# A change to a kernel

A Trainium2 kernel in Tile. Each change is traced through the code before it is run; then its result is given, and at the end why.

## The inputs

From the reference program:

~~~python
kernel_name = 'mk_conv_seq_d1_conv_nhwc128_f3ea0d'
~~~

The reference program's inputs, by name, type and shape:

~~~text
x: float32 [2, 256, 128, 128]
L0_conv_ln_t_w: float32 [128]
L0_conv_ln_t_b: float32 [128]
L0_conv_t_wi: float32 [384, 128]
L0_conv_t_bi: float32 [384]
L0_conv_t_wo: float32 [128, 128]
L0_conv_t_bo: float32 [128]
L0_conv_ln_f_w: float32 [128]
L0_conv_ln_f_b: float32 [128]
L0_conv_f_wi: float32 [384, 128]
L0_conv_f_bi: float32 [384]
L0_conv_f_wo: float32 [128, 128]
L0_conv_f_bo: float32 [128]
L0_conv_ln_n_w: float32 [128]
L0_conv_ln_n_b: float32 [128]
L0_conv_w1: float32 [512, 128]
L0_conv_b1: float32 [512]
L0_conv_w2: float32 [128, 512]
L0_conv_b2: float32 [128]
~~~

## The kernel

This version passes the check below.

~~~python
import math
from contextlib import ExitStack
from functools import partial
import concourse.bass as bass
import concourse.tile as tile
from concourse import mybir
from concourse.masks import make_identity
from concourse._compat import with_exitstack
F32 = mybir.dt.float32
BF16 = mybir.dt.bfloat16
I32 = mybir.dt.int32
AF = mybir.ActivationFunctionType
ALU = mybir.AluOpType
AX = mybir.AxisListType
PSUM = bass.MemoryType.PSUM
DRAM = bass.MemoryType.DRAM
P = 128
H = 4
D = 32
BAND = 16
EPS = 1e-5
NEG = -1e38
NT = 4
GA = 8
GB = 16
RUN = 32
SAFE = 30.0
LARGE = 1e20
EXP_SET = "natural_log_exp_and_others"
class Consts:
    pass
def load_constants(ctx, tc, x, t_wiT, t_woT, f_wiT, f_woT, w1T, w2T, cols, rows):
    nc = tc.nc
    B, T, FB, C = x.shape
    k = Consts()
    k.NI = w1T.shape[1] // P
    const = ctx.enter_context(tc.tile_pool(name="const", bufs=1))
    k.const = const
    k.cols = const.tile([P, 16], F32, name="cols_sb")
    nc.sync.dma_start(k.cols, cols)
    k.rows = const.tile([P, 3, C], F32, name="rows_sb")
    for i in range(3):
        nc.sync.dma_start(k.rows[:, i, :], rows[i : i + 1, :].partition_broadcast(P).squeeze(1))
    k.x0 = const.tile([P, NT, NT, C], F32, name="x0")
    for i in range(NT):
        f = i // (T // P) * NT
        nc.sync.dma_start(k.x0[rows_of(i)], BoundedPath.of_times(x[0], i, slice(f, f + NT)))
    def weight(src, n, name):
        t = const.tile([P, n], F32, name=name)
        nc.scalar.dma_start(t, src)
        return t
    k.wiT = (weight(t_wiT, 3 * C, "t_wiT_sb"), weight(f_wiT, 3 * C, "f_wiT_sb"))
    k.woT = (weight(t_woT, C, "t_woT_sb"), weight(f_woT, C, "f_woT_sb"))
    k.w1T = weight(w1T, k.NI * P, "w1T_sb")
    k.w2T = const.tile([P, k.NI, C], F32, name="w2T_sb")
    nc.scalar.dma_start(k.w2T, w2T.rearrange("(j p) c -> p j c", p=P))
    k.ident = const.tile([P, P], F32, name="ident")
    make_identity(nc, k.ident)
    k.mhalf = const.tile([P, NT], F32, name="mhalf")
    nc.vector.memset(k.mhalf, -0.5)
    dram = ctx.enter_context(tc.tile_pool(name="dram", bufs=1, space=DRAM))
    k.x1 = [dram.tile([T, FB, C], F32, name=f"x1_{b}") for b in range(B)]
    return k
def shifted_path(tc, k, x, out):
    nc = tc.nc
    B, T, FB, C = x.shape
    NI = k.NI
    NC_T = T // P
    scale = 1.0 / math.sqrt(D)
    with ExitStack() as ctx:
        gconst = ctx.enter_context(tc.tile_pool(name="gconst", bufs=1))
        xpool = ctx.enter_context(tc.tile_pool(name="gx", bufs=3))
        work = ctx.enter_context(tc.tile_pool(name="gwork", bufs=3))
        small = ctx.enter_context(tc.tile_pool(name="gsmall", bufs=6))
        ps_s = ctx.enter_context(tc.tile_pool(name="gps_s", bufs=2, space=PSUM))
        ps = ctx.enter_context(tc.tile_pool(name="gps", bufs=4, space=PSUM))
        ident_b = gconst.tile([P, P], BF16, name="ident_b")
        nc.vector.tensor_copy(ident_b, k.ident)
        mask_t = gconst.tile([P, 3, P], BF16, name="mask_t")
        nc.gpsimd.memset(mask_t, 0.0)
        for n in (0, 2):
            nc.gpsimd.affine_select(
                out=mask_t[:, n, :], in_=mask_t[:, n, :], compare_op=ALU.is_ge, fill=NEG, base=0,
                pattern=[[-1, P]], channel_multiplier=1,
            )
        mask_f = gconst.tile([P, NT, P], BF16, name="mask_f")
        nc.gpsimd.memset(mask_f, 0.0)
        for s in (1, -1):
            nc.gpsimd.affine_select(
                out=mask_f, in_=mask_f, compare_op=ALU.is_ge, fill=NEG, base=BAND,
                pattern=[[0, NT], [-s, P]], channel_multiplier=s,
            )
        bqs = []
        for i in (2, 7):
            t = gconst.tile([P, 1], F32, name=f"bqs{i}")
            nc.vector.tensor_scalar_mul(t, k.cols[:, i : i + 1], scale)
            bqs.append(t)
        def col(i):
            return k.cols[:, i : i + 1]
        def norm_transposed(src, w_col, b_col):
            stats = small.tile([P, NT, 6], F32, name="stats")
            mv = small.tile([P, NT, 2], F32, name="mv")
            for i in range(NT):
                nc.vector.bn_stats(stats[:, i, :], src(i))
                nc.vector.bn_aggr(mv[:, i, :], stats[:, i, :])
            rstd = small.tile([P, NT], F32, name="rstd")
            nc.gpsimd.tensor_scalar(rstd, mv[:, :, 1], EPS, None, ALU.add)
            nc.gpsimd.tensor_tensor(rstd, rstd, k.mhalf, ALU.pow)
            xh = work.tile([P, NT, C], F32, name="xh")
            xp = ps.tile([P, NT * P], F32, name="xp", tag="ps")
            for i in range(NT):
                nc.vector.tensor_scalar(
                    xh[:, i, :], src(i), mv[:, i, 0:1], rstd[:, i : i + 1], ALU.subtract, ALU.mult
                )
                nc.tensor.transpose(xp[:, i * P : (i + 1) * P], xh[:, i, :], k.ident)
            xnT = work.tile([P, NT * P], F32, name="xnT")
            nc.scalar.activation(xnT, xp, AF.Identity, bias=col(b_col), scale=col(w_col))
            return xnT
        def attention(src, dst, which, banks, mask, exp_after):
            c0 = 5 * which
            xnT = norm_transposed(src, c0, c0 + 1)
            wi, wo = k.wiT[which], k.woT[which]
            qp = ps.tile([P, NT * P], F32, name="qp", tag="ps")
            nc.tensor.matmul(qp, wi[:, 0:C], xnT, start=True, stop=True)
            qT = work.tile([P, NT * P], F32, name="qT")
            nc.scalar.activation(qT, qp, AF.Identity, bias=bqs[which], scale=scale)
            kp = ps.tile([P, NT * P], F32, name="kp", tag="ps")
            nc.tensor.matmul(kp, wi[:, C : 2 * C], xnT, start=True, stop=True)
            kT = work.tile([P, NT * P], F32, name="kT")
            nc.scalar.activation(kT, kp, AF.Identity, bias=col(c0 + 3), scale=1.0)
            vp = ps.tile([P, NT, C], F32, name="vp", tag="ps")
            for i in range(NT):
                nc.tensor.matmul(
                    vp[:, i], xnT[:, i * P : (i + 1) * P], wi[:, 2 * C : 3 * C], start=True, stop=True
                )
            v = work.tile([P, NT, C], F32, name="v")
            nc.vector.tensor_copy(v, vp)
            pT = {}
            for bi, (rows_, _) in enumerate(banks):
                nb = sum(len(ks) for _, _, ks in rows_)
                nr = len(rows_)
                for hp in range(H // 2):
                    sp = ps_s.tile([P, 2, 512], F32, name="sp")
                    for j in range(2):
                        nc.tensor.matmul(
                            sp[:, j, 0 : nb * P], ident_b, mask.rearrange("p a b -> p (a b)"),
                            start=True, stop=False,
                        )
                    for ri, (qi, n, ks) in enumerate(rows_):
                        for j in range(2):
                            r = slice((2 * hp + j) * D, (2 * hp + j + 1) * D)
                            nc.tensor.matmul(
                                sp[:, j, n * P : (n + len(ks)) * P],
                                qT[r, qi * P : (qi + 1) * P],
                                kT[r, ks[0] * P : (ks[-1] + 1) * P],
                                start=False, stop=(ri == nr - 1),
                            )
                    nmax = small.tile([P, 2, nr], F32, name="nmax")
                    if nr == nb:
                        nc.vector.tensor_reduce(
                            nmax, sp[:, :, 0 : nb * P].rearrange("p j (n k) -> p j n k", k=P),
                            AX.X, ALU.max, negate=True,
                        )
                    else:
                        for ri, (_, n, ks) in enumerate(rows_):
                            nc.vector.tensor_reduce(
                                nmax[:, :, ri : ri + 1], sp[:, :, n * P : (n + len(ks)) * P],
                                AX.X, ALU.max, negate=True,
                            )
                    p = work.tile([P, 2, nb * P], F32, name="p", tag="p")
                    rsum = small.tile([P, 2, nr], F32, name="rsum")
                    for j in range(2):
                        for ri, (_, n, ks) in enumerate(rows_):
                            e = nc.scalar.activation(
                                p[:, j, n * P : (n + len(ks)) * P],
                                sp[:, j, n * P : (n + len(ks)) * P],
                                AF.Exp, bias=nmax[:, j, ri : ri + 1], scale=1.0,
                                accum_out=rsum[:, j, ri : ri + 1],
                            )
                            order_act(e, exp_after)
                            last_exp[0] = e.ins
                    nc.vector.reciprocal(rsum, rsum)
                    if nr == nb:
                        pv = p.rearrange("p j (n k) -> p (j n) k", k=P)
                        nc.gpsimd.tensor_tensor(
                            pv, pv,
                            rsum.rearrange("p j n -> p (j n)").unsqueeze(2).to_broadcast([P, 2 * nb, P]),
                            ALU.mult,
                        )
                    else:
                        for ri, (_, n, ks) in enumerate(rows_):
                            pv = p[:, :, n * P : (n + len(ks)) * P]
                            nc.gpsimd.tensor_tensor(
                                pv, pv, rsum[:, :, ri : ri + 1].to_broadcast([P, 2, len(ks) * P]),
                                ALU.mult,
                            )
                    for j in range(2):
                        tp = ps.tile([P, 512], F32, name="tp", tag="ps")
                        for n in range(nb):
                            nc.tensor.transpose(
                                tp[:, n * P : (n + 1) * P], p[:, j, n * P : (n + 1) * P], k.ident
                            )
                        t = work.tile([P, nb * P], F32, name="pT", tag="pT", bufs=6)
                        if j == 0:
                            nc.vector.tensor_copy(t, tp[:, 0 : nb * P])
                        else:
                            nc.scalar.copy(t, tp[:, 0 : nb * P])
                        pT[bi, 2 * hp + j] = t
            op = ps.tile([P, NT * P], F32, name="op", tag="ps")
            for bi, (_, cols_) in enumerate(banks):
                for c, (ki, n, m, qi) in enumerate(cols_):
                    first = c == 0 or qi >= cols_[c - 1][3] + cols_[c - 1][2]
                    last = c == len(cols_) - 1 or cols_[c + 1][3] >= qi + m
                    for h in range(H):
                        r = slice(h * D, (h + 1) * D)
                        nc.tensor.matmul(
                            op[r, qi * P : (qi + m) * P], v[:, ki, r], pT[bi, h][:, n * P : (n + m) * P],
                            start=first, stop=last,
                        )
            oT = work.tile([P, NT * P], F32, name="oT")
            nc.scalar.activation(oT, op, AF.Identity, bias=col(c0 + 4), scale=1.0)
            yp = ps.tile([P, NT, C], F32, name="yp", tag="ps")
            for i in range(NT):
                nc.tensor.matmul(yp[:, i], oT[:, i * P : (i + 1) * P], wo, start=True, stop=True)
            nc.vector.tensor_tensor(dst, yp, dst, ALU.add)
        last_exp = [None]
        last_gelu = [None]
        def order_act(ins, after):
            if after is not None:
                tc.add_manual_dep(
                    ins.ins, after.name,
                    mybir.DependencyInfo(mybir.DependencyClass.NoSync, mybir.DependencyReason.DATA),
                    reason="activation tables",
                )
        seq_per = NT // NC_T
        banks_t = []
        for s in range(seq_per):
            a = s * NC_T
            banks_t.append(([(a, 0, [a]), (a + 1, 1, [a, a + 1])], [(a, 0, 2, a), (a + 1, 2, 1, a + 1)]))
        for b in range(B):
            xv = x[b].rearrange("(o p) f c -> p o f c", p=P)
            x1v = k.x1[b].rearrange("(o p) f c -> p o f c", p=P)
            for f0 in range(0, FB, GA):
                xt = xpool.tile([P, GA, NC_T, C], F32, name="xt", tag="x")
                for o in range(NC_T):
                    nc.sync.dma_start(xt[:, :, o, :], xv[:, o, f0 : f0 + GA, :])
                for g in range(0, GA, seq_per):
                    cur = xt[:, g : g + seq_per].rearrange("p f o c -> p (f o) c")
                    rd = work.tile([P, NT, C], F32, name="rd")
                    nc.gpsimd.tensor_tensor(
                        rd, cur, k.rows[:, 0:1, :].to_broadcast([P, NT, C]), ALU.add
                    )
                    attention(lambda i: cur[:, i, :], rd, 0, banks_t, mask_t, None)
                    for o in range(NC_T):
                        nc.sync.dma_start(
                            x1v[:, o, f0 + g : f0 + g + seq_per, :],
                            rd.rearrange("p (f o) c -> p f o c", o=NC_T)[:, :, o, :],
                        )
        banks_f = [([(i, i, [i]) for i in range(NT)], [(i, i, 1, i) for i in range(NT)])]
        for b in range(B):
            x1v = k.x1[b].rearrange("t f c -> f t c")
            outv = out[b].rearrange("t f c -> f t c")
            for t0 in range(0, T, GB):
                xt = xpool.tile([P, GB, C], F32, name="xb", tag="x")
                nc.sync.dma_start(xt, x1v[:, t0 : t0 + GB, :])
                x2 = xpool.tile([P, GB, C], F32, name="x2", tag="x2", bufs=2)
                nc.gpsimd.tensor_tensor(
                    x2, xt, k.rows[:, 1:2, :].to_broadcast([P, GB, C]), ALU.add
                )
                after = last_gelu[0]
                for g in range(0, GB, NT):
                    attention(
                        lambda i: xt[:, g + i, :], x2[:, g : g + NT, :], 1, banks_f, mask_f, after
                    )
                after = last_exp[0]
                for g in range(0, GB, NT):
                    cur = x2[:, g : g + NT, :]
                    xnT = norm_transposed(lambda i: cur[:, i, :], 10, 11)
                    hT = work.tile([P, NI, NT * P], F32, name="hT", bufs=2)
                    for j in range(NI):
                        hp_ = ps.tile([P, NT * P], F32, name="hp", tag="ps")
                        nc.tensor.matmul(hp_, k.w1T[:, j * P : (j + 1) * P], xnT, start=True, stop=True)
                        e = nc.scalar.activation(hT[:, j, :], hp_, AF.Gelu, bias=col(12 + j), scale=1.0)
                        order_act(e, after)
                        last_gelu[0] = e.ins
                    res = work.tile([P, NT, C], F32, name="res")
                    nc.gpsimd.tensor_tensor(
                        res, cur, k.rows[:, 2:3, :].to_broadcast([P, NT, C]), ALU.add
                    )
                    zp = ps.tile([P, NT, C], F32, name="zp", tag="ps")
                    for i in range(NT):
                        for j in range(NI):
                            nc.tensor.matmul(
                                zp[:, i], hT[:, j, i * P : (i + 1) * P], k.w2T[:, j, :],
                                start=(j == 0), stop=(j == NI - 1),
                            )
                    nc.vector.tensor_tensor(res, zp, res, ALU.add)
                    nc.sync.dma_start(outv[:, t0 + g : t0 + g + NT, :], res)
def fold(tc, k):
    nc = tc.nc
    const = k.const
    C = P
    scale = 1.0 / math.sqrt(D)
    tensor, vector, scalar = InOrder(tc, nc.tensor), InOrder(tc, nc.vector), InOrder(tc, nc.scalar)
    def col(i):
        return k.cols[:, i : i + 1]
    k.ones = const.tile([P, P], F32, name="ones")
    nc.vector.memset(k.ones, 1.0)
    k.wf, k.bq = [], []
    tests = const.tile([P, 6], F32, name="tests")
    with tc.tile_pool(name="foldp", bufs=2) as fp, tc.tile_pool(name="foldps", bufs=1, space=PSUM) as pp:
        scalar.preload_act_table_set(EXP_SET)
        bp = pp.tile([P, 2], F32, name="bp")
        for a in range(2):
            tensor.matmul(bp[:, a : a + 1], k.wiT[a][:, 0:C], col(5 * a + 1), start=True, stop=True)
        for a in range(2):
            c0 = 5 * a
            wf = const.tile([P, 3 * C], F32, name=f"wf{a}")
            vector.tensor_scalar(wf[:, 0:C], k.wiT[a][:, 0:C], col(c0), scale, ALU.mult, ALU.mult)
            vector.tensor_scalar(wf[:, C : 3 * C], k.wiT[a][:, C : 3 * C], col(c0), None, ALU.mult)
            bq = const.tile([P, 1], F32, name=f"bq{a}")
            vector.tensor_scalar(bq, bp[:, a : a + 1], col(c0 + 2), scale, ALU.add, ALU.mult)
            k.wf.append(wf)
            k.bq.append(bq)
        brs = []
        for a in range(2):
            brp = pp.tile([1, P], F32, name=f"brp{a}")
            tensor.matmul(brp, k.bq[a], k.ident, start=True, stop=True)
            br = fp.tile([1, P], F32, name="br")
            scalar.copy(br, brp)
            brs.append(br)
        for a in range(2):
            wf, wo = k.wf[a], k.woT[a]
            br = brs[a]
            gk = pp.tile([P, P], F32, name="gk", tag=f"gk{a}")
            tensor.matmul(gk, wf[:, C : 2 * C], wf[:, C : 2 * C], start=True, stop=True)
            gq = pp.tile([P, P], F32, name="gq", tag=f"gq{a}")
            tensor.matmul(gq, wf[:, 0:C], wf[:, 0:C], start=True, stop=False)
            tensor.matmul(gq, br, br, start=False, stop=True)
            gs = fp.tile([P, P], F32, name="gs")
            scalar.copy(gs, gk)
            vector.tensor_tensor(gs, gq, gs, ALU.mult)
            for h in range(H):
                r = rows_of(h)
                vector.tensor_reduce(tests[r, 3 * a : 3 * a + 1], gs[r, r], AX.X, ALU.add)
            for j, w in ((1, wf[:, 2 * C : 3 * C]), (2, wo)):
                sq = fp.tile([P, P], F32, name="sq")
                scalar.activation(sq, w, AF.Square, accum_out=tests[:, 3 * a + j : 3 * a + j + 1])
        tp = pp.tile([P, 6], F32, name="tp")
        tensor.matmul(tp, k.ones, tests, start=True, stop=True)
        ok = fp.tile([P, 6], F32, name="ok")
        for a in range(2):
            vector.tensor_scalar(
                ok[:, 3 * a : 3 * a + 1], tp[:, 3 * a : 3 * a + 1], SAFE * SAFE / (C * (C + 1)), None, ALU.is_le
            )
            vector.tensor_scalar(
                ok[:, 3 * a + 1 : 3 * a + 3], tp[:, 3 * a + 1 : 3 * a + 3], LARGE, None, ALU.is_le
            )
        allok = fp.tile([P, 1], F32, name="allok")
        vector.tensor_reduce(allok, ok, AX.X, ALU.min)
        flag = const.tile([P, 1], I32, name="flag")
        vector.tensor_copy(flag, allok)
    return nc.values_load(flag[0:1, 0:1], min_val=0, max_val=1)
def by_rows(t):
    return t.rearrange("p (t i q) -> p i t q", i=NT, q=D)
def by_tile(t):
    return t.rearrange("p (i t q) -> p i t q", i=NT, q=D)
class Group:
    def __init__(self, path, src, dst, before=None, store=None):
        self.path, self.src, self.dst = path, src, dst
        self.before, self.store = before, store
    def load(self):
        if self.before is not None:
            self.before()
    def bias(self):
        pass
    def statistics(self):
        path, vector = self.path, self.path.vector
        self.mv = path.small.tile([P, NT, 2], F32, name="mv", bufs=16)
        stats = path.small.tile([P, NT, 6], F32, name="stats")
        for i in range(NT):
            vector.bn_stats(stats[:, i, :], self.src()[:, i, :])
        for i in range(NT):
            vector.bn_aggr(self.mv[:, i, :], stats[:, i, :])
    def root(self):
        path, gpsimd = self.path, self.path.gpsimd
        self.rstd = path.small.tile([P, NT], F32, name="rstd", bufs=16)
        gpsimd.tensor_scalar(self.rstd, self.mv[:, :, 1], EPS, None, ALU.add)
        gpsimd.tensor_tensor(self.rstd, self.rstd, path.k.mhalf, ALU.pow)
    def root_by_scalar(self):
        path = self.path
        ln = path.small.tile([P, NT], F32, name="lnv")
        path.scalar.activation(ln, self.mv[:, :, 1], AF.Ln, bias=path.eps)
        self.root0 = path.small.tile([P, NT], F32, name="root0")
        path.scalar.activation(self.root0, ln, AF.Exp, scale=-0.5)
    def refine(self):
        path, vector, y = self.path, self.path.vector, self.root0
        t = path.small.tile([P, NT], F32, name="vy")
        vector.scalar_tensor_tensor(t, self.mv[:, :, 1], EPS, y, ALU.add, ALU.mult)
        vector.scalar_tensor_tensor(t, t, -0.5, y, ALU.mult, ALU.mult)
        self.rstd = path.small.tile([P, NT], F32, name="rstd", bufs=16)
        vector.scalar_tensor_tensor(self.rstd, t, 1.5, y, ALU.add, ALU.mult)
    def normalize(self):
        path, vector = self.path, self.path.vector
        row = D + 1
        run = 5 * row
        xh = path.work.tile([P, NT * run], F32, name="xh", bufs=2)
        self.xh = xh.rearrange("p (t c w) -> p c t w", t=NT, w=row)[:, 0:H, :, 0:D]
        for i in range(NT):
            a = i == NT - 1
            to = i * run - a * row
            vector.tensor_scalar(
                xh[:, to : to + run].rearrange("p (c w) -> p c w", w=row)[:, :, 0:D], self.src(i, a * D),
                self.mv[:, i, 0:1], self.rstd[:, i : i + 1], ALU.subtract, ALU.mult,
            )
    def turn(self):
        path = self.path
        z = path.work.tile([P, H, P], F32, name="z", bufs=2)
        path.vector.transpose(
            z.rearrange("p c (t q) -> p c t q", q=D), self.xh
        )
        self.turned = path.dram.tile([H, D, NT, P], F32, name="turned")
        for i in range(NT):
            path.sync.dma_start(self.turned[:, :, i, :].rearrange("c a x -> a c x"), z[rows_of(i)])
    def fetch(self):
        path = self.path
        self.xnT = path.work.tile([P, NT * P], F32, name="xnT")
        path.sync.dma_start(self.xnT, self.turned.rearrange("c a i x -> (c a) (i x)"))
    def first_half(self):
        pass
    def first_function(self):
        pass
    def first_mask(self):
        pass
    def second_half(self):
        pass
    def second_function(self):
        pass
    def second_mask(self):
        pass
    def queries_keys(self):
        pass
    def take_query(self):
        pass
    def take_key(self):
        pass
    def values(self):
        pass
    def take_values(self):
        pass
    def weigh(self):
        pass
    def invert(self):
        pass
    def divide(self):
        pass
    def output(self):
        pass
    def finish(self):
        pass
class Attention(Group):
    which = None
    place = {}
    def bias(self):
        self.path.gpsimd.tensor_tensor(
            self.dst(), self.src(), self.path.k.orow[self.which].unsqueeze(1).to_broadcast([P, NT, P]), ALU.add
        )
    def queries_keys(self):
        path = self.path
        wf = path.k.wf[self.which]
        self.qp = path.bank([P, NT * P], "qp", self.place.get("qp", path.held.pop("qp", None)))
        product(path, self.qp, wf[:, 0:P], self.xnT)
        self.kp = path.bank([P, NT * P], "kp", self.place.get("kp"))
        product(path, self.kp, wf[:, P : 2 * P], self.xnT)
    def take_query(self):
        path = self.path
        self.qT = path.work.tile([P, NT * P], F32, name="qT")
        path.scalar.activation(self.qT, self.qp, AF.Identity, bias=path.k.bq[self.which], scale=1.0)
    def take_key(self):
        path = self.path
        self.kT = path.work.tile([P, NT * P], F32, name="kT")
        path.scalar.copy(self.kT, self.kp)
    def values(self):
        path = self.path
        wv = path.k.wf[self.which][:, 2 * P : 3 * P]
        self.vp = path.bank([P, NT, P], "vp", self.place.get("vp"))
        for i in range(NT):
            product(path, self.vp[:, i], self.xnT[:, i * P : (i + 1) * P], wv)
    def take_values(self):
        path = self.path
        self.v = path.work.tile([P, NT, P], F32, name="v", bufs=4)
        path.scalar.copy(self.v, self.vp)
    def invert(self):
        path = self.path
        ln = path.work.tile([P, NT * P], F32, name="ln", bufs=2)
        path.scalar.activation(ln, self.rp, AF.Ln)
        self.r0 = path.work.tile([P, NT * P], F32, name="r0", bufs=2)
        path.scalar.activation(self.r0, ln, AF.Exp, scale=-1.0)
    def invert_exactly(self):
        self.r0 = None
        self.r = self.path.work.tile([P, NT * P], F32, name="ln", bufs=2)
        self.path.vector.reciprocal(self.r, self.rp)
    def divide(self):
        path, vector = self.path, self.path.vector
        if self.r0 is None:
            self.oT = path.work.tile([P, NT * P], F32, name="oT", bufs=2)
            u = path.work.tile([P, NT * P], F32, name="u", bufs=2)
            vector.tensor_tensor(by_rows(u), by_tile(self.op), by_tile(self.r), ALU.mult)
            vector.tensor_scalar(self.oT, u, -1.0, None, ALU.mult)
            return
        vector.tensor_tensor(self.rp, self.rp, self.r0, ALU.mult)
        u = path.work.tile([P, NT * P], F32, name="u", bufs=2)
        vector.scalar_tensor_tensor(u, self.rp, 2.0, self.r0, ALU.subtract, ALU.mult)
        self.oT = path.work.tile([P, NT * P], F32, name="oT", bufs=2)
        vector.tensor_tensor(by_rows(self.oT), by_tile(self.op), by_tile(u), ALU.mult)
    def output(self):
        path = self.path
        self.yp = path.bank([P, NT, P], "yp", self.place.get("yp", path.held.pop("yp", None)))
        for i in range(NT):
            product(path, self.yp[:, i], self.oT[:, i * P : (i + 1) * P], path.k.wn[self.which])
    def finish(self):
        self.path.vector.tensor_tensor(self.dst(), self.yp, self.dst(), ALU.add)
        if self.store is not None:
            self.store()
def rows_of(h):
    return slice(h * D, (h + 1) * D)
def product(path, out, weights, x):
    if not path.by_columns:
        path.tensor.matmul(out, weights, x, start=True, stop=True)
        return
    for c in range(P // D):
        path.tensor.matmul(out[rows_of(c)], weights[:, rows_of(c)], x, start=True, stop=True)
class OverTime(Attention):
    which = 0
    early, late = (1, 2), (0, 3)
    def first_tiles(self):
        path = self.path
        self.p0 = path.work.tile([P, 2, H, 2 * P], F32, name="p0", tag="p", bufs=3)
        self.s0 = {h: path.bank([P, 2, 2 * P], "sp", path.banks[f"a{h}"]) for h in range(H)}
    def second_tiles(self):
        path = self.path
        self.p1 = path.work.tile([P, 2, H, 2, P], F32, name="p1", tag="h", bufs=2)
        self.s1 = {h: path.bank([P, 2, P], "sp", path.banks[f"b{h}"]) for h in range(H)}
    def first_scores(self, h, s):
        r, a = rows_of(h), 2 * s * P
        self.path.tensor.matmul(
            self.s0[h][:, s], self.kT[r, a : a + P], self.qT[r, a : a + 2 * P], start=True, stop=True
        )
    def second_scores(self, h, s):
        r, a = rows_of(h), (2 * s + 1) * P
        self.path.tensor.matmul(
            self.s1[h][:, s], self.kT[r, a : a + P], self.qT[r, a : a + P], start=True, stop=True
        )
    def first_weights(self, heads):
        for h in heads:
            self.path.scalar.activation(self.p0[:, :, h], self.s0[h], AF.Exp)
    def second_weights(self, heads):
        for h in heads:
            self.path.scalar.activation(self.p1[:, :, h, 0], self.s1[h], AF.Exp)
    def mask(self, blk):
        path = self.path
        path.gpsimd.affine_select(
            out=blk, in_=blk, compare_op=ALU.is_ge, fill=path.zero, base=0,
            pattern=[[0, 2], [0, H], [1, P]], channel_multiplier=-1,
        )
    def mask_first(self):
        self.mask(self.p0[:, :, :, 0:P])
    def mask_second(self):
        self.mask(self.p1[:, :, :, 0])
    def add(self, s):
        self.path.gpsimd.tensor_tensor(self.p1[:, s, :, 1], self.p1[:, s, :, 0], self.p0[:, s, :, P : 2 * P], ALU.add)
    def weigh(self):
        path, v = self.path, self.v
        rp = path.bank([P, 2, 2, P], "rp", self.place.get("rp"))
        for n in range(2):
            for h in range(H):
                w = self.p1[:, :, h, 1] if n else self.p0[:, :, h, 0:P]
                path.tensor.matmul(rp[rows_of(h), :, n], path.k.ones[:, 0:D], w, start=True, stop=True)
        op = path.bank([P, 2, 2 * P], "op", self.place.get("op"))
        for s in range(2):
            for h in range(H):
                r = rows_of(h)
                path.tensor.matmul(op[r, s, :], v[:, 2 * s, r], self.p0[:, s, h], start=True, stop=False)
            for h in range(H):
                r = rows_of(h)
                path.tensor.matmul(
                    op[r, s, P : 2 * P], v[:, 2 * s + 1, r], self.p1[:, s, h, 0], start=False, stop=True
                )
        self.op = op.rearrange("p s q -> p (s q)")
        self.rp = rp.rearrange("p s n q -> p (s n q)")
def time_scores(old, new):
    if new is not None:
        new.first_tiles()
    if old is not None:
        old.second_tiles()
    for h, second, s in (
        (0, 1, 0), (1, 0, 0), (2, 0, 0), (3, 1, 0), (0, 1, 1), (3, 1, 1), (0, 0, 0), (3, 0, 0),
        (1, 0, 1), (2, 0, 1), (0, 0, 1), (3, 0, 1), (1, 1, 0), (2, 1, 0), (1, 1, 1), (2, 1, 1),
    ):
        if second and old is not None:
            old.second_scores(h, s)
        if not second and new is not None:
            new.first_scores(h, s)
class OverBands(Attention):
    which = 1
    by_vector = 1
    def scores(self, heads):
        path = self.path
        self.sp = {h: path.bank([P, NT * P], "sp") for h in heads}
        for i in range(NT):
            c = slice(i * P, (i + 1) * P)
            for h in heads:
                r = rows_of(h)
                path.tensor.matmul(self.sp[h][:, c], self.kT[r, c], self.qT[r, c], start=True, stop=True)
    def first_function(self):
        path = self.path
        for h in range(H - self.by_vector, H):
            sp = self.sp[h].rearrange("p (i q) -> p i q", i=NT)
            path.vector.tensor_tensor(sp, sp, path.band.unsqueeze(1).to_broadcast([P, NT, P]), ALU.add)
        for h in range(H):
            path.scalar.activation(self.p[:, h].rearrange("p i q -> p (i q)"), self.sp[h], AF.Exp)
    def first_mask(self):
        path = self.path
        for h in range(H - self.by_vector):
            blk = self.p[:, h]
            for s in (1, -1):
                path.gpsimd.affine_select(
                    out=blk, in_=blk, compare_op=ALU.is_ge, fill=path.zero, base=BAND,
                    pattern=[[0, NT], [-s, P]], channel_multiplier=s,
                )
    def first_half(self):
        self.p = self.path.work.tile([P, H, NT, P], F32, name="pf", tag="p", bufs=3)
        self.scores(range(H))
    def weigh(self):
        path = self.path
        path.held = dict(yp=path.turn_of_bank(), qp=path.turn_of_bank())
        self.rp = path.bank([P, NT * P], "rp")
        for h in range(H):
            path.tensor.matmul(
                self.rp[rows_of(h), :], path.k.ones[:, 0:D], self.p[:, h].rearrange("p i q -> p (i q)"),
                start=True, stop=True,
            )
        self.op = path.bank([P, NT * P], "op")
        for i in range(NT):
            c = slice(i * P, (i + 1) * P)
            for h in range(H):
                r = rows_of(h)
                path.tensor.matmul(self.op[r, c], self.v[:, i, r], self.p[:, h, i, :], start=True, stop=True)
class FeedForward(Group):
    def bias(self):
        path = self.path
        path.gpsimd.tensor_tensor(
            self.dst(), self.src(), path.k.rows[:, 2:3, :].to_broadcast([P, NT, P]), ALU.add
        )
    def hidden(self, js):
        path = self.path
        for j in js:
            self.hp[j] = path.bank([P, NT * P], "hp")
            path.tensor.matmul(self.hp[j], path.k.w1f[:, j * P : (j + 1) * P], self.xnT, start=True, stop=True)
    def gelus(self, js):
        path = self.path
        for j in js:
            path.scalar.activation(
                by_rows(self.hT[:, j, :]), by_tile(self.hp[j]), AF.Gelu,
                bias=path.k.b1[:, j : j + 1], scale=1.0,
            )
    def first_half(self):
        self.hp = {}
        self.hT = self.path.work.tile([P, self.path.k.NI, NT * P], F32, name="hT", tag="h", bufs=2)
        self.hidden((0, 1))
    def first_function(self):
        self.gelus((0, 1))
    def second_half(self):
        self.hidden((2, 3))
    def second_function(self):
        self.gelus((2, 3))
    def weigh(self):
        path, NI = self.path, self.path.k.NI
        self.zp = path.bank([P, NT, P], "zp")
        for i in range(NT):
            for j in range(NI):
                path.tensor.matmul(
                    self.zp[:, i], self.hT[:, j, i * P : (i + 1) * P], path.k.w2T[:, j, :],
                    start=(j == 0), stop=(j == NI - 1),
                )
    def divide(self):
        self.path.vector.tensor_tensor(self.dst(), self.zp, self.dst(), ALU.add)
        self.store()
class InOrder:
    def __init__(self, tc, engine):
        self.tc, self.engine = tc, engine
    def __getattr__(self, name):
        emit = getattr(self.engine, name)
        def pinned(*args, **kwargs):
            return self.tc.keep_in_program_order(emit(*args, **kwargs))
        return pinned
class BoundedPath:
    def __init__(self, ctx, tc, k):
        self.tc, self.nc, self.k = tc, tc.nc, k
        self.xpool = ctx.enter_context(tc.tile_pool(name="xpool", bufs=3))
        self.work = ctx.enter_context(tc.tile_pool(name="work", bufs=3))
        self.small = ctx.enter_context(tc.tile_pool(name="small", bufs=6))
        self.ps = ctx.enter_context(tc.tile_pool(name="ps", bufs=1, space=PSUM))
        self.next_bank = 0
        self.held = {}
        self.banks = dict(zip(("a1", "a2", "b0", "b3", "a0", "a3", "b1", "b2"), range(8)))
        self.tensor, self.vector = InOrder(tc, tc.nc.tensor), InOrder(tc, tc.nc.vector)
        self.scalar, self.gpsimd = InOrder(tc, tc.nc.scalar), InOrder(tc, tc.nc.gpsimd)
        self.sync = InOrder(tc, tc.nc.sync)
        self.dram = ctx.enter_context(tc.tile_pool(name="turns", bufs=3, space=DRAM))
        self.zero = 0.0
        self.once = once = ctx.enter_context(tc.tile_pool(name="once", bufs=1))
        self.eps = once.tile([P, 1], F32, name="eps")
        tc.nc.vector.memset(self.eps, EPS)
        self.band = once.tile([P, P], F32, name="band")
        tc.nc.gpsimd.memset(self.band, 0.0)
        for s in (1, -1):
            tc.nc.gpsimd.affine_select(
                out=self.band, in_=self.band, compare_op=ALU.is_ge, fill=-1e30, base=BAND,
                pattern=[[-s, P]], channel_multiplier=s,
            )
    def turn_of_bank(self):
        i, self.next_bank = self.next_bank, (self.next_bank + 1) % 8
        return i
    def bank(self, shape, name, i=None):
        return self.ps.tile(shape, F32, name=name, tag=f"ps{self.turn_of_bank() if i is None else i}")
    @staticmethod
    def of_times(ap, i, f):
        o = ap.shape[0] // P
        return ap.rearrange("(o t q) f c -> o q t f c", o=o, q=D)[i % o][:, :, f]
    @staticmethod
    def of_bands(ap, a, n):
        return ap[a : a + n].rearrange("t (m q) c -> q (t m) c", q=D)
    def quad(self, held, name, bufs):
        held[name] = self.xpool.tile([P, NT, NT, P], F32, name=name, tag=name, bufs=bufs)
    @staticmethod
    def longer(quad, i, a):
        return quad.rearrange("p s t c -> p (s t c)")[:, i * P - a : (i + 1) * P + D - a]
    def groups(self, x, out):
        nc, k = self.nc, self.k
        B, T, FB, C = x.shape
        NC_T = T // P
        for b in range(B):
            for f0 in range(0, FB, GA):
                held = {}
                def load(g, f0=f0, b=b, held=held):
                    if b == f0 == 0:
                        held["x"] = k.x0
                        return
                    if g == 0:
                        self.quad(held, "x", 4)
                    f = f0 + g // NC_T * NT
                    self.sync.dma_start(held["x"][rows_of(g)], self.of_times(x[b], g, slice(f, f + NT)))
                def store(g, f0=f0, b=b, held=held):
                    for i in range(NT if g % 2 else 0):
                        f = f0 + i // NC_T * NT + g
                        self.sync.dma_start(
                            self.of_times(k.x1[b], i, slice(f - 1, f + 1)), held["res"][rows_of(i), :, g - 1 : g + 1]
                        )
                def part(name, g, i=None, a=0, held=held):
                    if name == "res" and name not in held:
                        self.quad(held, "res", 2)
                    if i is not None:
                        return self.longer(held[name], i * NT + g, a)
                    return held[name][:, :, g]
                for g in range(NT):
                    yield OverTime(self, partial(part, "x", g), partial(part, "res", g), partial(load, g), partial(store, g))
        for b in range(B):
            for r0 in range(0, T, RUN):
                run = []
                for t0 in range(r0, r0 + RUN, GB):
                    held = {}
                    def load(g, t0=t0, b=b, held=held):
                        if g == 0:
                            self.quad(held, "x", 4)
                            self.quad(held, "x2", 2 * RUN // GB)
                        self.sync.dma_start(
                            held["x"][rows_of(g)].rearrange("q g t c -> q (g t) c"),
                            self.of_bands(k.x1[b], t0 + NT * g, NT),
                        )
                    def store(g, t0=t0, b=b, held=held):
                        for i in range(NT if g % 2 else 0):
                            self.sync.dma_start(
                                self.of_bands(out[b], t0 + NT * i + g - 1, 2),
                                held["res"][rows_of(i), g - 1 : g + 1].rearrange("q g t c -> q (g t) c"),
                            )
                    def part(name, g, i=None, a=0, held=held):
                        if name == "res" and name not in held:
                            self.quad(held, "res", 2)
                        if i is not None:
                            return self.longer(held[name], g * NT + i, a)
                        return held[name][:, g]
                    run += [(g, part, load, store) for g in range(NT)]
                for g, part, load, _ in run:
                    yield OverBands(self, partial(part, "x", g), partial(part, "x2", g), partial(load, g))
                for g, part, _, store in run:
                    yield FeedForward(self, partial(part, "x2", g), partial(part, "res", g), None, partial(store, g))
    def fold_rest(self):
        k, tensor, vector, scalar = self.k, self.tensor, self.vector, self.scalar
        C = P
        def col(i):
            return k.cols[:, i : i + 1]
        k.wn, k.orow = [], []
        for a in range(2):
            c0 = 5 * a
            bp = self.bank([P, 1], "bp")
            tensor.matmul(bp, k.wiT[a][:, 2 * C : 3 * C], col(c0 + 1), start=True, stop=True)
            bv = self.small.tile([P, 1], F32, name="bv")
            scalar.activation(bv, bp, AF.Identity, bias=col(c0 + 4))
            wn = self.once.tile([P, C], F32, name=f"wn{a}")
            scalar.mul(wn, k.woT[a], -1.0)
            k.wn.append(wn)
            orow = self.once.tile([P, C], F32, name=f"orow{a}")
            scalar.activation(orow, k.ones, AF.Copy, scale=bv)
            op = self.bank([P, C], "op")
            tensor.matmul(op, orow, k.woT[a], start=True, stop=True)
            vector.tensor_tensor(orow, op, k.rows[:, a, :], ALU.add)
            k.orow.append(orow)
        b1p = self.bank([P, k.NI], "b1p")
        for j in range(k.NI):
            tensor.matmul(b1p[:, j : j + 1], k.w1T[:, j * P : (j + 1) * P], col(11), start=True, stop=True)
        k.b1 = self.once.tile([P, k.NI], F32, name="b1")
        vector.tensor_tensor(k.b1, b1p, k.cols[:, 12 : 12 + k.NI], ALU.add)
        k.w1f = self.once.tile([P, k.NI * P], F32, name="w1f")
        scalar.activation(k.w1f, k.w1T, AF.Copy, scale=col(10))
    def warm(self):
        for _ in range(8):
            bank = self.bank([P, 3 * P], "warm")
            self.tensor.matmul(bank, self.k.ones, self.k.wf[0], start=True, stop=True)
    def run(self, x, out):
        groups = list(self.groups(x, out))
        def do(n, *names):
            if 0 <= n < len(groups):
                for name in names:
                    getattr(groups[n], name)()
        def at(n, kind):
            return 0 <= n < len(groups) and isinstance(groups[n], kind)
        def do_at(n, kind, *names):
            if at(n, kind):
                do(n, *names)
        A = RUN // NT
        self.scalar.preload_act_table_set(EXP_SET)
        for n in range(-12, len(groups) + 2):
            feeds = [at(n - 2 + i, FeedForward) for i in range(5)]
            bands = [at(n - 2 + i, OverBands) for i in range(5)]
            turn = feeds[2] and bands[1]
            old, new = (groups[i] if at(i, OverTime) else None for i in (n, n + 1))
            self.by_columns = at(n - 1, Attention)
            if bands[2] and feeds[1]:
                self.scalar.preload_act_table_set(EXP_SET)
            do_at(n + 4, FeedForward, "root")
            do(n, "first_half", "first_function", "first_mask")
            if old is not None or new is not None:
                time_scores(old, new)
                b = self.banks
                Attention.place = dict(rp=b["b0"], op=b["b3"], yp=b["a1"], qp=b["a2"], kp=b["b1"], vp=b["b2"])
            else:
                Attention.place = {}
            if old is not None:
                old.second_weights(old.late)
            if new is not None:
                new.first_weights(new.early)
            if old is not None:
                old.second_weights(old.early)
                old.mask_second()
                old.add(0)
            if turn:
                do(n, "second_half", "second_function")
            do_at(n + 3, OverTime, "fetch")
            do_at(n + 2, (OverBands, FeedForward), "fetch")
            for i in (2 * n + 12, 2 * n + 13) if n < -2 else (n + 10,) if n < 2 else ():
                if i >= NT:
                    do(i, "load")
            if n < -8 or n >= 0:
                do(n + 12, "load")
            if n >= 0:
                do_at(n + 5, OverTime, "statistics")
            do_at(n + 3, (OverBands, FeedForward), "normalize", "turn")
            do_at(n + 4, OverTime, "normalize", "turn")
            if n < 0:
                do(n + 5, "statistics")
            do_at(n + 5, FeedForward, "statistics")
            if n == -4:
                self.fold_rest()
                self.warm()
            do(n - 1, "weigh")
            do(n - 1, "invert_exactly" if turn else "invert")
            if new is not None:
                new.first_weights(new.late)
                new.mask_first()
            if old is not None:
                old.add(1)
            if bands[2] or turn or old is not None:
                do(n - 2, "output", "finish")
            do(n - 1, "divide")
            if not turn:
                do(n, "second_half", "second_function")
            if not bands[2]:
                do_at(n, FeedForward, "bias")
                do_at(n + A, OverBands, "bias")
                if at(n - 1, FeedForward) and at(n - 2, OverBands):
                    do_at(n + A - 1, OverBands, "statistics", "root")
                if not turn:
                    do_at(n + A, OverBands, "statistics")
                    if not at(n, OverTime):
                        do_at(n + A, OverBands, "root")
            do_at(n + 2, OverTime, "queries_keys", "take_query", "take_key")
            do_at(n + 1, OverBands, "queries_keys", "take_query", "take_key")
            do_at(n + 5, OverTime, "root_by_scalar", "refine")
            if at(n - 1, OverTime):
                do_at(n + A - 1, OverBands, "root_by_scalar", "refine")
            do_at(n, OverTime, "bias")
            if not bands[2] and not turn and old is None:
                do(n - 2, "output", "finish")
            do_at(n + 2, OverTime, "values", "take_values")
            do_at(n + 1, OverBands, "values", "take_values")
            if old is not None or new is not None:
                b = self.banks
                self.banks = dict(
                    a1=b["a1"], a2=b["a2"], b0=b["a0"], b3=b["a3"], a0=b["b0"], a3=b["b1"], b1=b["b3"], b2=b["b2"]
                )
def bounded_path(tc, k, x, out):
    with ExitStack() as ctx:
        BoundedPath(ctx, tc, k).run(x, out)
@with_exitstack
def conv_seq_kernel(
    ctx: ExitStack,
    tc: tile.TileContext,
    x: bass.AP,
    t_wiT: bass.AP,
    t_woT: bass.AP,
    f_wiT: bass.AP,
    f_woT: bass.AP,
    w1T: bass.AP,
    w2T: bass.AP,
    cols: bass.AP,
    rows: bass.AP,
    out: bass.AP,
):
    k = load_constants(ctx, tc, x, t_wiT, t_woT, f_wiT, f_woT, w1T, w2T, cols, rows)
    bounded = fold(tc, k)
    with tc.If(bounded > 0) as cmp:
        bounded_path(tc, k, x, out)
    with cmp.Else():
        shifted_path(tc, k, x, out)
def kernel(**inputs):
    import numpy as np
    import concourse.bacc as bacc
    from concourse.bass_utils import run_bass_kernel_spmd
    a = {k.removeprefix("L0_conv_"): np.asarray(v) for k, v in inputs.items()}
    C = a["x"].shape[-1]
    columns = []
    for k in ("t", "f"):
        columns += [a[f"ln_{k}_w"], a[f"ln_{k}_b"], *a[f"{k}_bi"].reshape(3, C)]
    columns += [a["ln_n_w"], a["ln_n_b"], *a["b1"].reshape(-1, C)]
    arrays = {
        "x": a["x"],
        "t_wiT": a["t_wi"].T,
        "t_woT": a["t_wo"].T,
        "f_wiT": a["f_wi"].T,
        "f_woT": a["f_wo"].T,
        "w1T": a["w1"].T,
        "w2T": a["w2"].T,
        "cols": np.stack(columns, axis=1),
        "rows": np.stack([a["t_bo"], a["f_bo"], a["b2"]]),
    }
    arrays = {f"in_{k}": np.ascontiguousarray(v) for k, v in arrays.items()}
    nc = bacc.Bacc("TRN2", target_bir_lowering=False, num_devices=1)
    args = [
        nc.dram_tensor(k, v.shape, mybir.dt.from_np(v.dtype), kind="ExternalInput").ap()
        for k, v in arrays.items()
    ]
    args.append(nc.dram_tensor("out", a["x"].shape, F32, kind="ExternalOutput").ap())
    with tile.TileContext(nc, schedule_with_timeline_sim=True) as tc:
        conv_seq_kernel(tc, *args)
    r = run_bass_kernel_spmd(nc, [arrays], core_ids=[0])
    return r.results[0]["out"]
~~~

## The check

Each version is built for the chip and then run in the instruction-level simulator with its race detector on. The run must end, and the outputs must be finite and agree with the reference within bounds. A version can fail by a data race, a semaphore race, a deadlock, NaN or inf, wrong values, a read of memory that it has not written, or a refusal by the build. The simulator fills memory that was never written with NaN and refuses most reads of bytes that still belong to an earlier tile. Tile gives a tile its slot at its first write; tiles of one tag take their slots in the order in which the code first writes them, while other ready work may be reordered; a deadlock over slots is found when the kernel is built.

## Change 1, to the kernel above

~~~diff
--- before.py
+++ after.py
@@ -607,11 +607,17 @@
     def scores(self, heads):
         path = self.path
         self.sp = {h: path.bank([P, NT * P], "sp") for h in heads}
+        half, reach = P // 2, P // 2 + BAND
         for i in range(NT):
-            c = slice(i * P, (i + 1) * P)
             for h in heads:
                 r = rows_of(h)
-                path.tensor.matmul(self.sp[h][:, c], self.kT[r, c], self.qT[r, c], start=True, stop=True)
+                for u in range(2):
+                    keys = slice(i * P + u * half, i * P + (u + 1) * half)
+                    q = i * P + u * (P - reach)
+                    path.tensor.matmul(
+                        self.sp[h][u * half : (u + 1) * half, q : q + reach], self.kT[r, keys],
+                        self.qT[r, q : q + reach], start=True, stop=True,
+                    )
     def first_function(self):
         path = self.path
         for h in range(H - self.by_vector, H):
~~~

### Trace

1. The diff has one hunk, in `OverBands.scores`.
   - It adds `half, reach = P // 2, P // 2 + BAND`, which is 64 and 80.
   - It drops the common slice `c`.
   - It replaces one matmul per (i, h) by two, for u = 0 and 1. The output is `self.sp[h][u * half : (u + 1) * half, q : q + reach]`, the stationary operand `self.kT[r, keys]`, the moving operand `self.qT[r, q : q + reach]`.
   - The PSUM tiles are still `sp`, [128, 512] F32, one bank each, tags `ps0` to `ps7`. No semaphore, SBUF tag or tile shape changes.

2. Indices by hand.
   - i = 0, u = 0: keys 0:64, q = 0, output partitions 0:64, columns 0:80.
   - i = 0, u = 1: keys 64:128, q = 0 + 1·(128 − 80) = 48, output partitions 64:128, columns 48:128.
   - i = 2: keys 256:320 with columns 256:336, then keys 320:384 with columns 304:384.
   - i = 3: keys 384:448 with columns 384:464, then keys 448:512 with columns 432:512.

   The last column is 511, so nothing leaves the bank or the operands.

3. Are the new operands legal? Contraction is 32 partitions at `rows_of(h)`, the same row start for both operands. M is 64, output starts at partition 0 or 64, and N is 80 fp32, contiguous. The Trainium skill's TensorE page takes the column tile from the output's start partition, at 0, 32, 64 or 96. Both starts fit, so no refusal arises here.

4. Could the second `start=True` in one bank harm the first? The PSUM page states that `first_mm` clears bits, not data, over the bank and the written quadrants. u = 0 writes quadrants 0 and 1, u = 1 quadrants 2 and 3. Every element is written once, with no later accumulation. The data of u = 0 stays.

5. Could two matmuls collide in a bank? Different heads use different row groups, but `self.sp = {h: path.bank([P, NT * P], "sp") for h in heads}` gives each head its own bank. Inside one bank, u = 0 and u = 1 share the row group `r` and differ by column tile. Concurrent access by different column tiles to disjoint partitions is permitted, so this place is sound.

6. Do the omitted scores matter mathematically? The mask keeps |query − key| ≤ 16. Keys 0..63 need queries up to 79, and columns 0:80 cover that. Keys 64..127 need queries from 48, and columns 48:128 cover that. All live scores are computed.

7. Which bytes of `sp` remain without a write? Per 128-column block: partitions 0:64, columns 80:128, and partitions 64:128, columns 0:48. That is 2 · 64 · 48 = 6144 of 16384 elements, in each of four blocks and four heads. The only writes between `path.bank(...)` and the first consumer are the loop's matmuls. `first_half` calls `self.scores(range(H))` and nothing else touches these banks; there is no memset.

8. Who reads them? `first_function`, called straight after `first_half`, was not narrowed.
   - For h = 3: `path.vector.tensor_tensor(sp, sp, path.band..., ALU.add)`, where `sp` is the whole [P, 4, 128] view.
   - For h = 0..2: `path.scalar.activation(self.p[:, h]..., self.sp[h], AF.Exp)` over all 512 columns and 128 partitions.

   Before the change, columns 0:512 on all partitions were written by the old slice `c`. Now the reads cover, for example, partition 0, columns 80:128, which this `sp` tile has never had written.

9. What lies in those bytes? The `ps` pool has `bufs=1` per tag, and all eight tags have served `warm`, the time attention banks and others before the first OverBands group. So the bytes belong to an earlier tile of that tag. The check refuses such a read.

10. Does the later mask rescue it? `first_mask` runs `affine_select` with fill zero on heads 0 to 2 after the Exp, and head 3 adds −1e30 to what it reads. Finite leftovers would become zero in `p`, which explains the design. Both act after or during the read, though, so the refused access comes first.

11. Weighing. Operand legality, bank sharing, accumulation bits and band coverage all close. What remains is certain on every schedule: the first OverBands group reads 6144 elements per block and head that its `sp` tile never received. NaN or wrong values would only follow afterwards, and the mask would mostly hide them. The forecast is a refusal of that read by the simulator, at the band add for head 3 or at an Exp over `self.sp[h]`.

Verdict before the run: it reads memory that it has not written, or goes out of bounds (chance of passing: 5 in 100).

### Result

The version read memory that it had not written, or went out of bounds.

~~~text
RuntimeError: Attempt to read data for psum tensor sp_21033 (id: 1813) accessed memory that's potentially conflicting with
  - yp_20951 (line 732, id: 1809)
~~~

## Trying a fix

Steps 7 to 9 found this fault: `sp_21033` (id 1813) is read where its two partial matmuls left bytes of `yp_20951` (line 732, id 1809). The repair must fill both off-band corners before the band add and Exp; masked scores fit there and keep the narrow products.

~~~diff
--- before.py
+++ after.py
@@ -621,4 +621,14 @@
     def first_function(self):
         path = self.path
+        half, reach = P // 2, P // 2 + BAND
+        for h in range(H):
+            sp = self.sp[h].rearrange("p (i q) -> p i q", i=NT)
+            for u in range(2):
+                rest = slice(u * half, (u + 1) * half)
+                gap = slice(0, P - reach) if u else slice(reach, P)
+                path.vector.tensor_copy(
+                    sp[rest, :, gap],
+                    path.band[rest, gap].unsqueeze(1).to_broadcast([half, NT, P - reach]),
+                )
         for h in range(H - self.by_vector, H):
             sp = self.sp[h].rearrange("p (i q) -> p i q", i=NT)
~~~

The copies fill partitions 0:64, columns 80:128, and partitions 64:128, columns 0:48, of every block, so each `sp` is complete before it is read. `band` holds -1e30 throughout both corners; Exp gives zero, and head 3 reaches a finite -2e30. Eight Vector copies per group need no new tile. Vector already waited there for head 3, behind the other heads in TensorE order, so a new deadlock is unlikely; acceptance of the sliced broadcast remains the main risk. Chance of passing: 86 in 100.

The patched version passed the check.

The run confirms that filling both corners ends the refused read and that the narrowed products then give results within bounds; the patched version was not run on a chip. The patch cures the fault and keeps the change whole. It gives up an overlap: the Exp of heads 0 to 2, whose input bank only TensorE had written before, now also waits for Vector copies into that bank. The "must" above is too strong: the band add and the Exp could instead be narrowed and the corners of `p` set to zero before the masks read them (not run).

## Why change 1 failed

The deciding rule is the check's own: most reads of bytes still held by an earlier tile are refused, the band add's and the Exp's here among them, whatever a later mask does with the value. The `ps` pool has one buffer per tag, so a new `sp` starts over its predecessor's bytes. Before the change the slice `c` protected the readers: its four full 128 × 128 products wrote each bank whole.

On a chip, heads 0 to 2 would exponentiate stale values and then zero those places by `affine_select`; head 3 adds −1e30, so moderate finite leftovers vanish in the Exp. With such leftovers the results would stand; not run.

The trace in hindsight. Steps 7 to 9 decided it. Step 9 listed `warm`, "the time attention banks and others" as earlier owners; the message gives `yp`, which `Attention.output` allocates, so it fits that list.

Step 4 is false in "Every element is written once": that holds only for the columns and partitions that the two products cover, and step 7 counts the elements that are never written. Step 11's count per block and head agrees with the recount: 16384 − 2 · 64 · 80 = 6144. Step 10's order holds: the masks come after or during the refused read.

The failing run stopped at a read and so left the kept data of step 4 and the band coverage of step 6 untested. The patched version keeps the same products and passed, which agrees with the legal operands of step 3, the kept data of step 4 and the band coverage of step 6. Step 5 concerns a bank collision; the patched version, with the same products, passed with the race detector on.

To carry over. When the writes to a tile are narrowed to its live part, list every later read of that tile and check that each element it covers is still written before that read, even where a mask afterwards discards the value.
